# A change to a kernel

A Trainium2 kernel in raw Bass. Each change is traced through the code before it is run; then its result is given, and at the end why.

## The kernel

This version passes the check below. Parts that the changes do not touch are left out, as marked.

~~~python
from contextlib import ExitStack
import concourse.bass as bass
from concourse import mybir
F32 = mybir.dt.float32
F32R = mybir.dt.float32r
BF16 = mybir.dt.bfloat16
I32 = mybir.dt.int32
U32 = mybir.dt.uint32
ALU = mybir.AluOpType
ACT = mybir.ActivationFunctionType
AX_X = mybir.AxisListType.X
EPS = 1e-5
ROUND = 12582912.0
NOWHERE = 1048576.0
LOWEST = -3.0e38
def gnn_moe(nc, x, src, dst, gnn_w, gnn_b, gate_w, re_w1, re_b1, re_w2, re_b2, se_w1, se_b1, se_w2, se_b2, out):
    N, D = x.shape
    NE = src.shape[0]
    E, _, F = re_w1.shape
    SH = se_w1.shape[0]
    TOP = 4
    KC = D // 128
    J = 4
    P = 125
    T = N // P
    G = T // J
    GN = P * J
    NB = NE // P
    K = 5
    NS = NB // K
    SB = K * P
    MC = E * F // 128
    SF = SH * F
    SH0 = 128 - SF
    LN = 13
    XS = 4
# ... lines 37 to 42 left out
    with ctx:
        def sb(name, shape, dt=F32, scope=ctx):
            return scope.enter_context(nc.sbuf_tensor(name, shape, dt))
        def sem(name):
            return ctx.enter_context(nc.semaphore(name))
        ps = ctx.enter_context(nc.psum_tensor("ps", [128, 8, 512], F32))
        in_place = ExitStack()
        low_rows = [sb(f"low_rows{i}", [128, J, D], F32R, in_place) for i in range(XS)]
        in_place.close()
        x_tile = [sb(f"x_tile{i}", [128, J, D]) for i in range(XS)]
        b1 = sb("b1", [128, MC + 1])
        ident = sb("ident", [128, 128])
        expert_of = sb("expert_of", [128, MC, 128], F32R)
        neg_half = sb("neg_half", [128, NB])
        half, inv_128, eps4, zero4 = sb("half", [128, J]), sb("inv_128", [128, J]), sb("eps4", [128, J]), sb("zero4", [128, J])
        dis, dis2x2 = sb("dis", [128, T]), sb("dis2x2", [128, T])
        s_node = sb("s_node", [128, T])
        table_row = sb("table_row", [128, T], U32)
        gb, w_sum, beta = sb("gb", [128, KC]), sb("w_sum", [128, KC]), sb("beta", [128, KC])
        early = ExitStack()
        at_src = sb("at_src", [128, NE], F32, early)
        a_src = sb("a_src", [128, NB, P], BF16, early)
        b_src = sb("b_src", [128, NB, T], BF16, early)
        a_dst16 = sb("a_dst16", [128, NB, P], BF16, early)
        picked = sb("picked", [128, NB, T], F32, early)
# ... lines 68 to 73 left out
        quot = sb("quot", [128, 2, NB], F32, early)
        quot_r = sb("quot_r", [128, 2, NB], F32, early)
        rest = sb("rest", [128, 2, NB], F32, early)
        deg = sb("deg", [128, T], F32, early)
# ... lines 78 to 85 stand in the diff
        not_before = sb("not_before", [128, SB], F32, early)
        node_f = sb("node_f", [128, 2, NB], F32, early)
        node_u = sb("node_u", [128, 2, NB], U32, early)
        deg_src = sb("deg_src", [128, NB], F32, early)
        dis_src = sb("dis_src", [128, NB], F32, early)
        degree = sb("degree", [128, T], F32, early)
        dis2 = sb("dis2", [128, T], F32, early)
# ... lines 93 to 95 left out
        kept = sb("kept", [128, NS, T], F32, early)
        newest = sb("newest", [128, NS, T], F32, early)
        no_edge = sb("no_edge", [128, T], F32, early)
        prior_f = sb("prior_f", [128, 2, NB], F32, early)
        prior_row = sb("prior_row", [128, NB], U32, early)
        with ExitStack() as in_place:
            low_more = sb("low_more", [128, NB - XS * J, D], F32R, in_place)
        x_more = sb("x_more", [128, NB - XS * J, D], F32, early)
        e_hi = sb("e_hi", [128, 2, K, D], F32R, early)
        same = sb("same", [128, 2, (K * (K + 1) // 2) * P], F32R, early)
        sums = sb("sums", [128, 2, K, D], F32, early)
# ... lines 107 to 132 stand in the diff
        st2, sc2 = sb("st2", [128, J, 6]), sb("sc2", [128, LN, J])
        lg = sb("lg", [128, J, E + TOP])
        top8 = sb("top8", [128, J, 8])
        left = sb("left", [128, J, E + TOP])
# ... lines 137 to 142 stand in the diff
        deg_counted, deg_ready, deg_looked, deg_src_ready = (
            sem("deg_counted"), sem("deg_ready"), sem("deg_looked"), sem("deg_src_ready"))
        same_ready, last_ready, last_spread, newest_ready = (
            sem("same_ready"), sem("last_ready"), sem("last_spread"), sem("newest_ready"))
# ... lines 147 to 153 stand in the diff
        e_stats_ready, e_mv_ready, e_scalars, e_normed = sem("e_stats_ready"), sem("e_mv_ready"), sem("e_scalars"), sem("e_normed")
        e_split_hi, e_split_lo, e_summed = sem("e_split_hi"), sem("e_split_lo"), sem("e_summed")
        prior_clear, prior_in, sum_ready, table_in = sem("prior_clear"), sem("prior_in"), sem("sum_ready"), sem("table_in")
        x_loaded = [sem(f"x_loaded{i}") for i in range(XS)]
        stored = [sem(f"stored{i}") for i in range(XS)]
        u_zeroed, u_in, idx_copied = sem("u_zeroed"), sem("u_in"), sem("idx_copied")
        st1_done, ln1_done = sem("st1_done"), sem("ln1_done")
        z_scaled, z_ready, z_turned = sem("z_scaled"), sem("z_ready"), sem("z_turned")
        zT_hi_ok, zT_lo_ok = sem("zT_hi_ok"), sem("zT_lo_ok")
        gnn_done, x1_done = sem("gnn_done"), sem("x1_done")
        st2_done, ln2_done = sem("st2_done"), sem("ln2_done")
        xn_ready, xn_turned = sem("xn_ready"), sem("xn_turned")
        xT_hi_ok, xT_lo_ok = sem("xT_hi_ok"), sem("xT_lo_ok")
        ffn1_done, act_done = sem("ffn1_done"), sem("act_done")
        lg_turned, gated, tanh_done = sem("lg_turned"), sem("gated"), sem("tanh_done")
        comb_turned, h_hi_ok, h_lo_ok = sem("comb_turned"), sem("h_hi_ok"), sem("h_lo_ok")
        spread, weighed = sem("spread"), sem("weighed")
        ffn2_done, out_ready = sem("ffn2_done"), sem("out_ready")
# ... lines 172 to 177 left out
        W_BANK = [6, 7, 6, 7]
# ... lines 179 to 182 left out
        def f32(ap):
            return ap.bitcast(F32)
# ... lines 185 to 195 left out
        def edge_rows(b):
            return x_tile[b // J][0:P, b % J, :] if b < XS * J else x_more[0:P, b - XS * J, :]
# ... lines 198 to 204 left out
        block = ctx.enter_context(nc.Block())
        @block.sync
        def _(sp):
            sp.dma_start(idx_rows[:, 0, :], src.rearrange("(b q) -> b q", q=P)).then_inc(idx_in, 16)
# ... lines 209 to 219 stand in the diff
                             re_w1[:, rows, :].rearrange("e p f -> p e f")).then_inc(w1_in, 16)
                sp.dma_start(w1_n[:, c, MC, SH0:128].rearrange("p (j f) -> p j f", f=F),
                             se_w1[:, rows, :].rearrange("j p f -> p j f")).then_inc(w1_in, 16)
            def write_sums(s):
                for b0, b1_ in ((0, 3), (3, K)):
                    sp.wait_ge(sum_ready, K * s + b1_)
                    rows_v = table[(K * s + b0) * P:(K * s + b1_) * P, :].rearrange("(i q) d -> q i d", q=P)
                    for rows in (slice(0, HALF), slice(HALF, P)):
                        sp.dma_start(rows_v[rows, :, :], sums[rows, s % 2, b0:b1_, :]).then_inc(table_in, 16)
            def load(k, u):
                g, slot, rnd = steps(k, u)
                after(sp, stored[slot], 32 * rnd)
                for rows in (slice(0, HALF), slice(HALF, P)):
                    sp.dma_start(x_tile[slot][rows, :, :].rearrange("p j d -> p (j d)"),
                                 x_v[rows, bass.ds(g * J * D, J * D)]).then_inc(x_loaded[slot], 16)
            def store(k, u):
                g, slot, rnd = steps(k, u)
                sp.wait_ge(out_ready, J * (g + 1))
                for rows in (slice(0, HALF), slice(HALF, P)):
                    sp.dma_start(out_v[rows, bass.ds(g * J * D, J * D)],
                                 x_tile[slot][rows, :, :].rearrange("p j d -> p (j d)")).then_inc(stored[slot], 16)
            def first():
                for s in range(NS):
# ... lines 243 to 250 stand in the diff
                        sp.dma_start(w2_n[0:E, MC, :], re_b2).then_inc(w2_in, 16)
                        sp.dma_start(w2_n[E:E + SH, MC, :], se_b2).then_inc(w2_in, 16)
                        sp.dma_start(w2_n[SH0:128, MC, :], se_w2.rearrange("j f d -> (j f) d")).then_inc(w2_in, 16)
            def body(k, u):
# ... lines 255 to 257 left out
            with sp.Fori(0, (G - XS) // XS) as k:
# ... lines 259 to 262 left out
            for slot in range(XS):
                sp.wait_ge(stored[slot], 32 * len(range(slot, G, XS)))
        @block.gpsimd
        def _(pool):
            gp = nc.gpsimd
            gp.memset(ident[:, :], 0.0).then_inc(consts, 1)
            gp.memset(expert_f[:, :, :], 0.0).then_inc(consts, 1)
            gp.memset(not_before[:, :], 1.0).then_inc(consts, 1)
            gp.memset(neg_half[:, :], -0.5).then_inc(consts, 1)
            gp.iota(row_iota[:, :], [[1, 128]], base=0, channel_multiplier=0).then_inc(consts, 1)
            gp.iota(edge_row[:, :], [[P, NB]], base=1, channel_multiplier=1).then_inc(consts, 1)
            gp.memset(half[:, :], 0.5).then_inc(consts, 1)
            gp.memset(inv_128[:, :], 4.0 / D).then_inc(consts, 1)
            gp.memset(eps4[:, :], 4.0 * EPS).then_inc(consts, 1)
            gp.memset(zero4[:, :], 0.0).then_inc(consts, 1)
# ... lines 278 to 287 left out
            gp.tensor_copy(expert_of[:, :, :], expert_f[:, :, :]).then_inc(consts, 1)
# ... lines 289 to 292 left out
            def edge_scalars(s):
# ... lines 294 to 296 left out
                gp.tensor_scalar(e_sc[0:P, 0, cols], e_mv[0:P, cols, 1], EPS, None, ALU.add).then_inc(e_scalars, 1)
                pool.wait_ge(e_scalars, at + 1)
                pool.wait_ge(deg_src_ready, 2 * (s + 1))
                gp.tensor_tensor(e_sc[0:P, 1, cols], e_sc[0:P, 0, cols], deg_src[0:P, cols], ALU.mult).then_inc(e_scalars, 1)
                pool.wait_ge(e_scalars, at + 2)
                gp.tensor_tensor(e_sc[0:P, 2, cols], e_sc[0:P, 1, cols], neg_half[0:P, cols], ALU.pow).then_inc(e_scalars, 1)
                pool.wait_ge(e_scalars, at + 3)
                gp.tensor_tensor(e_sc[0:P, 3, cols], e_sc[0:P, 2, cols], e_mv[0:P, cols, 0], ALU.mult).then_inc(e_scalars, 1)
                pool.wait_ge(e_scalars, at + 4)
                gp.tensor_scalar(e_sc[0:P, 4, cols], e_sc[0:P, 3, cols], -1.0, None, ALU.mult).then_inc(e_scalars, 1)
            def clear_prior(s):
                if s >= 2:
                    pool.wait_ge(table_in, 64 * (s - 1))
                gp.memset(sums[0:P, s % 2, :, :], 0.0).then_inc(prior_clear, 1)
            def gather_prior(s):
                pool.wait_ge(prior_clear, s)
                pool.wait_ge(prior_rows, 4 * s)
                pool.wait_ge(table_in, 64 * s)
                for i in range(K):
                    gp.indirect_dma_start(sums[0:P, s % 2, i, :], None, table[0:s * SB, :],
                                          bass.IndirectOffsetOnAxis(prior_row[0:P, K * s + i:K * s + i + 1], 0),
                                          bounds_check=s * SB - 1, oob_is_err=False).then_inc(prior_in, 16)
            def dis_quarter(n):
                cols = slice(n * NB, (n + 1) * NB)
                gp.tensor_tensor(dis[0:P, cols], degree[0:P, cols], neg_half[0:P, :], ALU.pow).then_inc(dis_ready, 1)
            pool.wait_ge(node_ready, 3)
            for b in range(3 * K):
                gather_edges(b)
            edge_scalars(0)
            for b in range(3 * K, NB):
# ... lines 327 to 343 stand in the diff
                tt(t[0:P, 1, :], stats[0:P, :, 1], stats[0:P, :, 4], ALU.subtract).then_inc(done, 1)
                tt(t[0:P, 2, :], stats[0:P, :, 2], stats[0:P, :, 5], ALU.add).then_inc(done, 1)
                pool.wait_ge(done, at + 3)
                tt(t[0:P, 3, :], t[0:P, 1, :], t[0:P, 1, :], ALU.mult).then_inc(done, 1)
                tt(t[0:P, 4, :], t[0:P, 2, :], inv_128[0:P, :], ALU.mult).then_inc(done, 1)
                tt(t[0:P, 5, :], t[0:P, 0, :], half[0:P, :], ALU.mult).then_inc(done, 1)
# ... lines 350 to 354 left out
                tt(t[0:P, 8, :], t[0:P, 7, :], neg_half[0:P, 0:J], ALU.pow).then_inc(done, 1)
            def ln1(k, u):
# ... lines 357 to 360 left out
                pool.wait_ge(st1_done, J * (g + 1))
                half_rstd(st1, sc1, ln1_done, at)
                pool.wait_ge(ln1_done, at + 9)
                gp.tensor_tensor(sc1[0:P, 9, :], sc1[0:P, 8, :], dis2x2[0:P, cols], ALU.mult).then_inc(ln1_done, 1)
                pool.wait_ge(ln1_done, at + 10)
                gp.tensor_tensor(sc1[0:P, 10, :], sc1[0:P, 9, :], sc1[0:P, 5, :], ALU.mult).then_inc(ln1_done, 1)
                pool.wait_ge(ln1_done, at + 11)
                pool.wait_ge(idx_copied, g + 1)
# ... lines 369 to 380 stand in the diff
                                          bounds_check=table_end, oob_is_err=False).then_inc(u_in, 16)
            def ln2(k, u):
                g, _, _ = steps(k, u)
# ... lines 384 to 388 left out
                gp.tensor_tensor(sc2[0:P, 9, :], sc2[0:P, 8, :], sc2[0:P, 8, :], ALU.add).then_inc(ln2_done, 1)
                pool.wait_ge(ln2_done, at + 10)
                gp.tensor_tensor(sc2[0:P, 10, :], sc2[0:P, 9, :], sc2[0:P, 5, :], ALU.mult).then_inc(ln2_done, 1)
# ... lines 392 to 401 stand in the diff
                fetch(k, u + 2)
                ln2(k, u + 1)
            def last(k, u):
# ... lines 405 to 408 left out
        def _(act):
            sc = nc.scalar
            def turn_evacuate(n, bank):
                act.wait_ge(at_turned, n + 1)
# ... lines 413 to 423 stand in the diff
                    act.wait_ge(e_normed, b + 1)
                    sc.activation(e_hi[0:P, s % 2, b - K * s, :], edge_rows(b), ACT.Copy).then_inc(e_split_hi, 1)
            for n in range(5):
                turn_evacuate(n, 3 + n)
            act.wait_ge(hot_ready, 3)
# ... lines 429 to 450 stand in the diff
                g, slot, _ = steps(k, u)
                act.wait_ge(ln1_done, LN * (g + 1))
                for j in range(J):
                    after(act, z_turned, J * (g - 1) + j + 1)
                    sc.activation(z_tile[0:P, j, :], x_tile[slot][0:P, j, :], ACT.Identity,
                                  bias=sc1[0:P, 11, j:j + 1], scale=sc1[0:P, 9, j:j + 1]).then_inc(z_scaled, 1)
            def scale2(k, u):
                g, slot, _ = steps(k, u)
                act.wait_ge(ln2_done, (LN - 1) * (g + 1))
                for j in range(J):
                    after(act, xn_turned, J * (g - 1) + j + 1)
                    sc.activation(xn_tile[0:P, j, :], x_tile[slot][0:P, j, :], ACT.Identity,
                                  bias=sc2[0:P, 11, j:j + 1], scale=sc2[0:P, 9, j:j + 1]).then_inc(xn_ready, 1)
            def z_hi(k, u, j):
                g, _, _ = steps(k, u)
                act.wait_ge(z_turned, J * g + j + 1)
                sc.activation(zT_hi[:, j, :, :].rearrange("p c q -> p (c q)"), ps[:, TR[j % 2], 0:KC * P],
                              ACT.Copy).then_inc(zT_hi_ok, 1)
            def xn_hi(k, u, j):
                g, _, _ = steps(k, u)
                act.wait_ge(xn_turned, J * g + j + 1)
                sc.activation(xT_hi[:, :, j, :], ps[:, TR[j % 2], 0:KC * P].rearrange("p (c q) -> p c q", q=P),
                              ACT.Copy).then_inc(xT_hi_ok, 1)
            def gelu(k, u, m):
# ... lines 475 to 477 left out
                sc.activation(hid[:, m, :], ps[:, BANK[1 + m], 0:GN], ACT.Gelu, bias=b1[:, m:m + 1]).then_inc(act_done, 1)
            def h_high(k, u, m):
                g, _, _ = steps(k, u)
                act.wait_ge(weighed, J * g + m + 1)
                sc.activation(h_hi[:, m, :], hid[:, m, :], ACT.Copy).then_inc(h_hi_ok, 1)
# ... lines 483 to 496 left out
            def body(k, u, more=2):
# ... lines 498 to 500 left out
                sc.activation(logits_f[0:E, :], ps[0:E, BANK[0], 0:GN], ACT.Copy).then_inc(act_done, 1)
                after(act, h_lo_ok, 6 * (g - 1) + 1)
                sc.activation(hid[SH0:128, MC, :], ps[SH0:128, BANK[0], 0:GN], ACT.Gelu,
                              bias=b1[SH0:128, MC:MC + 1]).then_inc(act_done, 1)
                act.wait_ge(act_done, 6 * g + 2)
                sc.activation(h_hi[SH0:128, MC, :], hid[SH0:128, MC, :], ACT.Copy).then_inc(h_hi_ok, 1)
# ... lines 507 to 533 left out
        def _(dve):
# ... lines 535 to 567 left out
            def edge_same(s):
                if s >= 2:
                    dve.wait_ge(e_summed, K * (s - 1))
                for i in range(K):
                    b, first, w = K * s + i, same_cols(i, i).start, (K - i) * P
                    v.scalar_tensor_tensor(out=same[0:P, s % 2, first:first + w], in0=dst_bc[0:P, b * P:b * P + w],
                                           scalar=node_f[0:P, 1, b:b + 1], in1=not_before[0:P, 0:w], op0=ALU.is_equal,
                                           op1=ALU.mult, accum_out=matches[0:P, b:b + 1]).then_inc(same_ready, 1)
            def edge_last(s):
                cols = slice(K * s, K * (s + 1))
                dve.wait_ge(same_ready, K * (s + 1))
                v.scalar_tensor_tensor(out=last_row[0:P, cols], in0=matches[0:P, cols], scalar=1.0, in1=edge_row[0:P, cols],
                                       op0=ALU.is_equal, op1=ALU.mult).then_inc(last_ready, 1)
                dve.wait_ge(last_ready, 2 * s + 1)
                v.tensor_tensor(b_last[0:P, cols, :], b_dst[0:P, cols, :], spread_over(last_row, s), ALU.mult).then_inc(last_ready, 1)
            def edge_newest(s):
                here = ps[0:P, 5, s * T:(s + 1) * T]
                dve.wait_ge(last_spread, s + 1)
                if s == 0:
                    v.tensor_copy(newest[0:P, 0, :], here).then_inc(newest_ready, 1)
                    return
                dve.wait_ge(newest_ready, 2 * s - 1)
                v.scalar_tensor_tensor(out=kept[0:P, s, :], in0=here, scalar=0.0, in1=newest[0:P, s - 1, :],
                                       op0=ALU.is_equal, op1=ALU.mult).then_inc(newest_ready, 1)
                dve.wait_ge(newest_ready, 2 * s)
                v.tensor_tensor(newest[0:P, s, :], here, kept[0:P, s, :], ALU.add).then_inc(newest_ready, 1)
            def prior_pick(s):
                cols = slice(K * s, K * (s + 1))
                at = 4 * (s - 1)
                dve.wait_ge(prior_looked, s)
                v.tensor_tensor(b_prior[0:P, cols, :], ps[0:P, 6 + (s - 1) % 2, 0:K * T].rearrange("p (b t) -> p b t", t=T),
                                b_dst[0:P, cols, :], ALU.mult).then_inc(prior_rows, 1)
                dve.wait_ge(prior_rows, at + 1)
                v.tensor_reduce(prior_f[0:P, 0, cols], b_prior[0:P, cols, :], AX_X, ALU.add).then_inc(prior_rows, 1)
                dve.wait_ge(prior_rows, at + 2)
                v.tensor_scalar(prior_f[0:P, 1, cols], prior_f[0:P, 0, cols], 0.0, NOWHERE, ALU.is_equal, ALU.mult).then_inc(prior_rows, 1)
                dve.wait_ge(prior_rows, at + 3)
                v.scalar_tensor_tensor(out=prior_row[0:P, cols], in0=prior_f[0:P, 0, cols], scalar=-1.0,
                                       in1=prior_f[0:P, 1, cols], op0=ALU.add, op1=ALU.add).then_inc(prior_rows, 1)
            def deg_pick(s):
                cols = slice(K * s, K * (s + 1))
                dve.wait_ge(deg_looked, s + 1)
                v.tensor_tensor(picked[0:P, cols, :], ps[0:P, s, 0:K * T].rearrange("p (b t) -> p b t", t=T),
                                b_src[0:P, cols, :], ALU.mult).then_inc(deg_src_ready, 1)
                dve.wait_ge(deg_src_ready, 2 * s + 1)
                v.tensor_reduce(deg_src[0:P, cols], picked[0:P, cols, :], AX_X, ALU.add).then_inc(deg_src_ready, 1)
            def edge_stats(s):
                dve.wait_ge(xe_in[s], 16 * K)
                for b in range(K * s, K * (s + 1)):
                    v.bn_stats(e_stats[0:P, b, :], edge_rows(b)).then_inc(e_stats_ready, 1)
# ... lines 618 to 620 left out
            def edge_lo(s):
                for b in range(K * s, K * (s + 1)):
                    dve.wait_ge(e_split_hi, b + 1)
                    v.tensor_tensor(low_edge_rows(b), edge_rows(b), f32(e_hi[0:P, s % 2, b - K * s, :]),
                                    ALU.subtract).then_inc(e_split_lo, 1)
            def edge_add(s):
                dve.wait_ge(prior_in, 16 * K * s)
                for i in range(K):
                    dve.wait_ge(e_summed, K * s + i + 1)
                    v.tensor_tensor(sums[0:P, s % 2, i, :], ps[0:P, i, :], sums[0:P, s % 2, i, :], ALU.add).then_inc(sum_ready, 1)
            dve.wait_ge(bc_in, 16)
            dve.wait_ge(consts, 12)
            edge_same(0)
            edge_last(0)
# ... lines 635 to 641 stand in the diff
            dve.wait_ge(deg_src_ready, 2 * NS)
            dve.wait_ge(consts, 14)
# ... lines 644 to 651 stand in the diff
            edge_newest(1)
# ... lines 653 to 693 stand in the diff
            v.tensor_tensor(dis2x2[0:P, :], dis2[0:P, :], dis2[0:P, :], ALU.add).then_inc(s_ready, 1)
# ... lines 695 to 712 stand in the diff
                after(dve, ln1_done, LN * g)
                for j in range(J):
                    v.bn_stats(st1[0:P, j, :], x_tile[slot][0:P, j, :]).then_inc(st1_done, 1)
            def add_edges(k, u):
                g, _, _ = steps(k, u)
                dve.wait_ge(u_in, 64 * (g + 1))
                for j in range(J):
                    dve.wait_ge(z_scaled, J * g + j + 1)
                    v.scalar_tensor_tensor(out=z_tile[0:P, j, :], in0=u_tile[0:P, j, :], scalar=sc1[0:P, 12, j:j + 1],
                                           in1=z_tile[0:P, j, :], op0=ALU.mult, op1=ALU.add).then_inc(z_ready, 1)
            def z_low(k, u, j):
                g, _, _ = steps(k, u)
                dve.wait_ge(zT_hi_ok, J * g + j + 1)
                hi = zT_hi[:, j, :, :].rearrange("p c q -> p (c q)")
                v.tensor_tensor(zT_lo[:, j, :, :].rearrange("p c q -> p (c q)"), ps[:, TR[j % 2], 0:KC * P], f32(hi),
                                ALU.subtract).then_inc(zT_lo_ok, 1)
            def xn_low(k, u, j):
                g, _, _ = steps(k, u)
                dve.wait_ge(xT_hi_ok, J * g + j + 1)
                v.tensor_tensor(xT_lo[:, :, j, :], ps[:, TR[j % 2], 0:KC * P].rearrange("p (c q) -> p c q", q=P),
                                f32(xT_hi[:, :, j, :]), ALU.subtract).then_inc(xT_lo_ok, 1)
            def residual1(k, u, j):
                g, slot, _ = steps(k, u)
                x_j = x_tile[slot][0:P, j, :]
# ... lines 737 to 742 left out
                v.bn_stats(st2[0:P, j, :], x_j).then_inc(st2_done, 1)
# ... lines 744 to 748 left out
            def weigh(k, u, m):
# ... lines 750 to 752 left out
                v.tensor_tensor(hid[:, m, :], ps[:, SPREAD[m % 2], 0:GN], hid[:, m, :], ALU.mult).then_inc(weighed, 1)
            def h_low(k, u, m):
                g, _, _ = steps(k, u)
                dve.wait_ge(h_hi_ok, 6 * g + 3 + m)
                v.tensor_tensor(h_lo[:, m, :], hid[:, m, :], f32(h_hi[:, m, :]), ALU.subtract).then_inc(h_lo_ok, 1)
            def wide(col):
                return col.unsqueeze(2).to_broadcast((P, J, E))
            def gate_probs(k, u):
# ... lines 761 to 764 left out
                v.tensor_copy(lg[0:P, :, 0:E], ps[0:P, SMALL, :].rearrange("p (j e) -> p j e", e=128)[:, :, 0:E]).then_inc(gated, 1)
                dve.wait_ge(gated, at + 1)
                v.tensor_reduce(gs[0:P, 4, :], lg[0:P, :, 0:E], AX_X, ALU.max).then_inc(gated, 1)
                for j in range(J):
                    v.max(top8[0:P, j, :], lg[0:P, j, 0:E]).then_inc(gated, 1)
                dve.wait_ge(gated, at + 6)
                v.tensor_tensor(gt[0:P, 0], lg[0:P, :, 0:E], wide(gs[0:P, 4, :]), ALU.subtract).then_inc(gated, 1)
                v.memset(top8[0:P, :, TOP:8], LOWEST).then_inc(gated, 1)
            def gate_combine(k, u):
# ... lines 774 to 776 left out
                v.tensor_scalar(gt[0:P, 2], gt[0:P, 1], -1.0, 1.0, ALU.mult, ALU.add).then_inc(gated, 1)
# ... lines 778 to 780 left out
                v.scalar_tensor_tensor(out=gt[0:P, 4], in0=gt[0:P, 1], scalar=1.0, in1=gt[0:P, 3],
                                       op0=ALU.add, op1=ALU.mult).then_inc(gated, 1)
# ... lines 783 to 787 left out
                v.scalar_tensor_tensor(out=gt[0:P, 5], in0=gt[0:P, 4], scalar=-1.0, in1=wide(gs[0:P, 1, :]),
                                       op0=ALU.add, op1=ALU.mult).then_inc(gated, 1)
                for j in range(J):
                    v.match_replace(left[0:P, j, :], top8[0:P, j, :], lg[0:P, j, :], -LOWEST).then_inc(gated, 1)
                dve.wait_ge(tanh_done, 2 * g + 2)
                v.tensor_scalar(gt[0:P, 7], gt[0:P, 6], -1.0, 1.0, ALU.mult, ALU.add).then_inc(gated, 1)
# ... lines 794 to 796 left out
                v.scalar_tensor_tensor(out=gt[0:P, 9], in0=gt[0:P, 6], scalar=1.0, in1=gt[0:P, 8],
                                       op0=ALU.add, op1=ALU.mult).then_inc(gated, 1)
                dve.wait_ge(gated, at + 21)
                v.scalar_tensor_tensor(out=gt[0:P, 10], in0=left[0:P, :, 0:E], scalar=-LOWEST, in1=gt[0:P, 9],
                                       op0=ALU.is_equal, op1=ALU.mult).then_inc(gated, 1)
                dve.wait_ge(gated, at + 22)
                v.tensor_reduce(gs[0:P, 2, :], gt[0:P, 10], AX_X, ALU.add).then_inc(gated, 1)
                dve.wait_ge(gated, at + 23)
                v.reciprocal(gs[0:P, 3, :], gs[0:P, 2, :]).then_inc(gated, 1)
# ... lines 806 to 812 stand in the diff
                stats1(0, 1)
                for j in range(J):
                    residual1(0, 0, j)
# ... lines 816 to 820 left out
            def body(k, u, more=2):
                g, _, _ = steps(k, u)
                if more == 2:
                    stats1(k, u + 2)
                gate_probs(k, u)
                dve.wait_ge(h_hi_ok, 6 * g + 1)
                v.tensor_tensor(h_lo[SH0:128, MC, :], hid[SH0:128, MC, :], f32(h_hi[SH0:128, MC, :]),
                                ALU.subtract).then_inc(h_lo_ok, 1)
# ... lines 829 to 834 left out
                v.tensor_tensor(h_lo[0:E + SH, MC, :], ps[0:E + SH, SMALL, 0:GN], f32(h_hi[0:E + SH, MC, :]),
                                ALU.subtract).then_inc(h_lo_ok, 1)
# ... lines 837 to 870 left out
        def _(pe):
# ... lines 872 to 903 left out
            def spread_last(s):
                if s == 0:
                    pe.wait_ge(at_ready, 9)
                    pe.wait_ge(a_dst_ready, 1)
                pe.wait_ge(last_ready, 2 * s + 2)
                for i in range(K):
                    b = K * s + i
                    op = t.matmul(ps[0:P, 5, s * T:(s + 1) * T], a_dst[0:P, b, :], b_last[0:P, b, :], start=i == 0, stop=i == K - 1)
                op.then_inc(last_spread, 1)
            def look_prior(s):
                pe.wait_ge(newest_ready, 2 * s - 1)
                if s == 1:
                    pe.wait_ge(at_ready, 10)
                if s == 3:
                    pe.wait_ge(prior_rows, 1)
                for i in range(K):
                    b = K * s + i
                    op = t.matmul(ps[0:P, 6 + (s - 1) % 2, i * T:(i + 1) * T], at_dst[0:P, b * P:(b + 1) * P],
                                  newest[0:P, s - 1, :], start=True, stop=True)
                op.then_inc(prior_looked, 1)
            def sum_edges(s):
                for i in range(K):
                    pe.wait_ge(same_ready, K * s + i + 1)
                    pe.wait_ge(e_split_lo, K * s + i + 1)
                    if s:
                        pe.wait_ge(sum_ready, K * (s - 1) + i + 1)
                    elif i < NS:
                        pe.wait_ge(deg_src_ready, 2 * i + 1)
                    for i2 in range(i + 1):
                        for low in range(2):
                            rhs = low_edge_rows(K * s + i2) if low else e_hi[0:P, s % 2, i2, :]
# ... lines 935 to 964 stand in the diff
                if j >= 2:
                    pe.wait_ge(zT_lo_ok, J * g + j - 1)
                else:
                    after(pe, xT_lo_ok, J * (g - 2) + j + 3)
                for c in range(KC):
                    op = t.transpose(ps[:, TR[j % 2], c * P:(c + 1) * P], z_tile[0:P, j, c * 128:(c + 1) * 128],
                                     ident[0:P, 0:P])
                op.then_inc(z_turned, 1)
            def turn_xn(k, u, j, more):
# ... lines 974 to 979 left out
                for c in range(KC):
                    op = t.transpose(ps[:, TR[j % 2], c * P:(c + 1) * P], xn_tile[0:P, j, c * 128:(c + 1) * 128],
                                     ident[0:P, 0:P])
# ... lines 983 to 1017 left out
            def ffn2(k, u, j, more):
# ... lines 1019 to 1025 left out
                for m in order:
# ... lines 1027 to 1029 left out
                    for lhs, rhs in passes(h_hi, h_lo, w2_hi, w2_lo):
# ... lines 1031 to 1034 left out
            def turn_logits(k, u):
# ... lines 1036 to 1038 left out
                for j in range(J):
                    op = t.transpose(ps[0:P, SMALL, j * 128:(j + 1) * 128], logits_f[:, j * P:(j + 1) * P], ident[:, :])
                op.then_inc(lg_turned, 1)
            def turn_comb(k, u):
                g, _, _ = steps(k, u)
                pe.wait_ge(gated, GATE * (g + 1))
                for j in range(J):
                    op = t.transpose(ps[0:E + SH, SMALL, j * P:(j + 1) * P], comb[0:P, j, :], ident[0:P, 0:P])
                op.then_inc(comb_turned, 1)
            def spread_comb(k, u, m):
# ... lines 1049 to 1053 left out
                else:
                    after(pe, weighed, J * (g - 1) + m + 3)
                for n, part in enumerate((h_hi, h_lo)):
                    op = t.matmul(ps[:, SPREAD[m % 2], 0:GN], expert_of[:, m, :], part[:, MC, :], start=n == 0, stop=n == 1)
# ... lines 1058 to 1064 stand in the diff
                    gnn(0, 0, j, steady=False)
                for j in range(J):
                    turn_z(0, 1, j)
                for j in range(J):
# ... lines 1069 to 1125 left out
~~~

## The check

Each version is built for the chip and then run in the instruction-level simulator with its race detector on. The run must end, and the outputs must be finite and agree with the reference within bounds. A version can fail by a data race, a semaphore race, a deadlock, NaN or inf, wrong values, a read of memory that it has not written, or a refusal by the build. The simulator fills memory that was never written with NaN and refuses most reads of bytes that still belong to an earlier tile.

## Change 1, to the kernel above

~~~diff
--- before.py
+++ after.py
@@ -78,8 +78,8 @@
         filler = sb("filler", [128, 320], F32, early)
         at_dst = sb("at_dst", [128, NE], F32, early)
         a_dst = sb("a_dst", [128, NB, P], F32, early)
+        b_norm = sb("b_norm", [128, NB, T], F32, early)
         b_dst = sb("b_dst", [128, NB, T], F32, early)
-        b_norm = sb("b_norm", [128, NB, T], F32, early)
         b_last = sb("b_last", [128, NB, T], F32, early)
         b_prior = sb("b_prior", [128, NB, T], F32, early)
         dst_bc = sb("dst_bc", [128, NE], I32, early)
@@ -107,26 +107,18 @@
         e_stats = sb("e_stats", [128, NB, 6], F32, early)
         e_mv = sb("e_mv", [128, NB, 2], F32, early)
         e_sc = sb("e_sc", [128, 5, NB], F32, early)
+        wn = sb("wn", [128, KC, D], F32, early)
+        gate_n = sb("gate_n", [E, D], F32, early)
         early.close()
         wg_lo = sb("wg_lo", [128, KC, D], F32R)
         with ExitStack() as as_read:
             w1_n = sb("w1_n", [128, KC, MC + 1, 128], F32, as_read)
         w1_lo = sb("w1_lo", [128, KC, MC + 1, 128], F32R)
-        with ExitStack() as as_read:
-            wn = sb("wn", [128, KC, D], F32, as_read)
-            gate_n = sb("gate_n", [E, D], F32, as_read)
         w1_hi = sb("w1_hi", [128, KC, MC + 1, 128], F32R)
         wg_hi = sb("wg_hi", [128, KC, D], F32R)
         with ExitStack() as as_read:
             w2_n = sb("w2_n", [128, MC + 1, D], F32, as_read)
         w2_lo, w2_hi = sb("w2_lo", [128, MC + 1, D], F32R), sb("w2_hi", [128, MC + 1, D], F32R)
-        u_tile = sb("u_tile", [128, J, D])
-        z_tile = sb("z_tile", [128, J, D])
-        zT_hi, zT_lo = sb("zT_hi", [128, J, KC, P], F32R), sb("zT_lo", [128, J, KC, P], F32R)
-        xn_tile = sb("xn_tile", [128, J, D])
-        xT_hi, xT_lo = sb("xT_hi", [128, KC, J, P], F32R), sb("xT_lo", [128, KC, J, P], F32R)
-        hid = sb("hid", [128, MC + 1, GN])
-        h_hi, h_lo = sb("h_hi", [128, MC + 1, GN], F32R), sb("h_lo", [128, MC + 1, GN], F32R)
         logits_f = sb("logits_f", [128, GN])
         row_idx = sb("row_idx", [128, J], U32)
         st1, sc1 = sb("st1", [128, J, 6]), sb("sc1", [128, LN, J])
@@ -137,6 +129,13 @@
         gt = sb("gt", [128, 12, J, E])
         gs = sb("gs", [128, 5, J])
         comb = sb("comb", [128, J, E + SH])
+        u_tile = sb("u_tile", [128, J, D])
+        z_tile = sb("z_tile", [128, J, D])
+        zT_hi, zT_lo = sb("zT_hi", [128, J, KC, P], F32R), sb("zT_lo", [128, J, KC, P], F32R)
+        xn_tile = sb("xn_tile", [128, J, D])
+        xT_hi, xT_lo = sb("xT_hi", [128, KC, J, P], F32R), sb("xT_lo", [128, KC, J, P], F32R)
+        hid = sb("hid", [128, MC + 1, GN])
+        h_hi, h_lo = sb("h_hi", [128, MC + 1, GN], F32R), sb("h_lo", [128, MC + 1, GN], F32R)
         idx_in, bc_in, w_in, w1_in, w2_in = sem("idx_in"), sem("bc_in"), sem("w_in"), sem("w1_in"), sem("w2_in")
         consts, copied, idx_turned, node_ready = sem("consts"), sem("copied"), sem("idx_turned"), sem("node_ready")
         hot_ready, at_turned, at_ready, a_dst_ready = sem("hot_ready"), sem("at_turned"), sem("at_ready"), sem("a_dst_ready")
@@ -147,7 +146,7 @@
         prior_looked, prior_rows, rows_ready = sem("prior_looked"), sem("prior_rows"), sem("rows_ready")
         dis_src_ready, dis_ready, b_norm_ready, s_summed, s_ready = (
             sem("dis_src_ready"), sem("dis_ready"), sem("b_norm_ready"), sem("s_summed"), sem("s_ready"))
-        w1_clear, w2_clear, b1_clear = sem("w1_clear"), sem("w2_clear"), sem("b1_clear")
+        main_free, w1_clear, w2_clear, b1_clear = sem("main_free"), sem("w1_clear"), sem("w2_clear"), sem("b1_clear")
         wsum_ready, w_biased, w_turned, w_hi, w_lo, gate_in, halved, cleared = (
             sem("wsum_ready"), sem("w_biased"), sem("w_turned"), sem("w_hi"), sem("w_lo"), sem("gate_in"), sem("halved"), sem("cleared"))
         xe_in = [sem(f"xe_in{s}") for s in range(NS)]
@@ -209,11 +208,12 @@
             sp.dma_start(idx_rows[:, 1, :], dst.rearrange("(b q) -> b q", q=P)).then_inc(idx_in, 16)
             sp.dma_start(dst_bc[0:P, :], dst.rearrange("(a e) -> a e", a=1).to_broadcast((P, NE))).then_inc(bc_in, 16)
             sp.dma_start(b1[:, 0:MC], re_b1.rearrange("(m a) f -> (a f) m", m=MC), allow_slow_non_contiguous=True).then_inc(w_in, 16)
+            sp.dma_start(wn[:, :, :], gnn_w.rearrange("(c p) i -> p c i", p=128)).then_inc(w_in, 16)
+            sp.dma_start(gate_n[:, :], gate_w).then_inc(w_in, 16)
+            sp.dma_start(gb[:, :], gnn_b.rearrange("(c p) -> p c", p=128), allow_slow_non_contiguous=True).then_inc(w_in, 16)
             sp.wait_ge(b1_clear, 1)
             sp.dma_start(b1[SH0:128, MC:MC + 1], se_b1.rearrange("j (f a) -> (j f) a", a=1), allow_slow_non_contiguous=True).then_inc(w_in, 16)
             sp.wait_ge(w1_clear, 1)
-            sp.dma_start(wn[:, :, :], gnn_w.rearrange("(c p) i -> p c i", p=128)).then_inc(w_in, 16)
-            sp.dma_start(gate_n[:, :], gate_w).then_inc(w_in, 16)
             for c in range(KC):
                 rows = slice(c * 128, (c + 1) * 128)
                 sp.dma_start(w1_n[:, c, 0:MC, :].rearrange("p m (a f) -> p (m a) f", f=F),
@@ -243,8 +243,6 @@
                     write_sums(s)
                     sp.wait_ge(e_summed, K * (s + 1))
                     load(0, s)
-                    if s == 0:
-                        sp.dma_start(gb[:, :], gnn_b.rearrange("(c p) -> p c", p=128), allow_slow_non_contiguous=True).then_inc(w_in, 16)
                     if s == NS - 2:
                         sp.wait_ge(w2_clear, 1)
                         sp.dma_start(w2_n[:, 0:MC, :], re_w2.rearrange("(m a) f d -> (a f) m d", m=MC)).then_inc(w2_in, 16)
@@ -327,17 +325,18 @@
                 gather_edges(b)
             edge_scalars(1)
             clear_prior(1)
+            gp.tensor_tensor(dis_src[0:P, :], deg_src[0:P, :], neg_half[0:P, :], ALU.pow).then_inc(dis_src_ready, 1)
             edge_scalars(2)
             gather_prior(1)
             clear_prior(2)
             edge_scalars(3)
-            gp.tensor_tensor(dis_src[0:P, :], deg_src[0:P, :], neg_half[0:P, :], ALU.pow).then_inc(dis_src_ready, 1)
+            dis_quarter(0)
             gather_prior(2)
             clear_prior(3)
-            dis_quarter(0)
+            dis_quarter(1)
+            dis_quarter(2)
             gather_prior(3)
-            for n in range(1, T // NB):
-                dis_quarter(n)
+            dis_quarter(3)
             def half_rstd(stats, t, done, at):
                 tt = gp.tensor_tensor
                 tt(t[0:P, 0, :], stats[0:P, :, 1], stats[0:P, :, 4], ALU.add).then_inc(done, 1)
@@ -369,12 +368,14 @@
                 pool.wait_ge(u_zeroed, g + 1)
                 gp.tensor_tensor(sc1[0:P, 11, :], s_node[0:P, cols], sc1[0:P, 10, :], ALU.subtract).then_inc(ln1_done, 1)
                 gp.tensor_tensor(sc1[0:P, 12, :], dis[0:P, cols], zero4[0:P, :], ALU.add).then_inc(ln1_done, 1)
-            def fetch(k, u):
+            def fetch(k, u, table_full=True):
                 g, _, _ = steps(k, u)
                 after(pool, z_ready, J * g)
                 gp.tensor_copy(row_idx[0:P, :], table_row[0:P, bass.ds(g * J, J)]).then_inc(idx_copied, 1)
                 gp.memset(u_tile[0:P, :, :], 0.0).then_inc(u_zeroed, 1)
                 ln1(k, u)
+                if not table_full:
+                    pool.wait_ge(table_in, 64 * NS)
                 for j in range(J):
                     gp.indirect_dma_start(u_tile[0:P, j, :], None, table,
                                           bass.IndirectOffsetOnAxis(row_idx[0:P, j:j + 1], 0),
@@ -392,10 +393,10 @@
                 pool.wait_ge(ln2_done, at + 11)
                 gp.tensor_tensor(sc2[0:P, 11, :], zero4[0:P, :], sc2[0:P, 10, :], ALU.subtract).then_inc(ln2_done, 1)
             def first():
-                pool.wait_ge(table_in, 64 * NS)
                 pool.wait_ge(rows_ready, 2)
+                pool.wait_ge(main_free, 1)
                 pool.wait_ge(s_ready, 4)
-                fetch(0, 0)
+                fetch(0, 0, table_full=False)
                 fetch(0, 1)
                 ln2(0, 0)
             def body(k, u):
@@ -413,11 +414,12 @@
                 at = at_src if n < 5 else at_dst
                 cols = slice(n % 5 * GN, (n % 5 + 1) * GN)
                 sc.activation(at[0:P, cols], ps[0:P, bank, 0:GN], ACT.Copy).then_inc(at_ready, 1)
-            def split_hi_edges(s):
+            def normalise(s):
                 act.wait_ge(e_scalars, 5 * (s + 1))
                 for b in range(K * s, K * (s + 1)):
                     sc.activation(edge_rows(b), edge_rows(b), ACT.Identity,
                                   bias=e_sc[0:P, 4, b:b + 1], scale=e_sc[0:P, 2, b:b + 1]).then_inc(e_normed, 1)
+            def high(s):
                 if s >= 2:
                     act.wait_ge(e_summed, K * (s - 1))
                 for b in range(K * s, K * (s + 1)):
@@ -429,22 +431,29 @@
             sc.activation(a_dst[0:P, :, :], a_dst16[0:P, :, :], ACT.Copy).then_inc(a_dst_ready, 1)
             for n in range(5, 10):
                 turn_evacuate(n, 5 + (n - 5) % 3)
-            split_hi_edges(0)
-            split_hi_edges(1)
+            normalise(0)
+            high(0)
+            normalise(1)
             for i in range(K):
                 act.wait_ge(e_summed, i + 1)
                 sc.activation(sums[0:P, 0, i, :], ps[0:P, i, :], ACT.Copy).then_inc(sum_ready, 1)
-            split_hi_edges(2)
+            high(1)
+            normalise(2)
+            high(2)
             act.wait_ge(wsum_ready, 3)
             for c in range(KC):
                 sc.activation(wn[:, c, :], wn[:, c, :], ACT.Identity, bias=beta[:, c:c + 1]).then_inc(w_biased, 1)
-            split_hi_edges(3)
-            for c in range(KC):
-                act.wait_ge(w_turned, c + 1)
+            normalise(3)
+            high(3)
+            def wg_high(c):
+                act.wait_ge(w_turned, c + 2)
                 sc.activation(wg_hi[:, c, :], ps[:, W_BANK[c], :], ACT.Copy).then_inc(w_hi, 1)
-            act.wait_ge(w_turned, KC + 1)
+            wg_high(0)
+            wg_high(1)
             act.wait_ge(gate_in, 1)
             sc.activation(w1_hi[:, :, :, :], w1_n[:, :, :, :], ACT.Copy).then_inc(w_hi, 1)
+            wg_high(2)
+            wg_high(3)
             act.wait_ge(halved, 1)
             sc.activation(w2_hi[:, :, :], w2_n[:, :, :], ACT.Copy).then_inc(w_hi, 1)
             def scale1(k, u):
@@ -635,7 +644,9 @@
             edge_stats(0)
             for s in range(NS):
                 deg_pick(s)
+            edge_newest(0)
             edge_stats(1)
+            edge_lo(0)
             edge_same(1)
             dve.wait_ge(at_ready, 6)
             dve.wait_ge(a_dst_ready, 1)
@@ -644,8 +655,6 @@
             dve.wait_ge(at_turned, 10)
             v.memset(w1_n[:, :, MC, E:SH0], 0.0).then_inc(w1_clear, 1)
             edge_last(1)
-            edge_newest(0)
-            edge_lo(0)
             prior_pick(1)
             edge_stats(2)
             edge_lo(1)
@@ -653,41 +662,33 @@
             edge_same(2)
             edge_last(2)
             prior_pick(2)
+            dve.wait_ge(dis_src_ready, 1)
+            v.tensor_tensor(b_norm[0:P], b_dst[0:P], dis_src[0:P, :].unsqueeze(2).to_broadcast((P, NB, T)), ALU.mult).then_inc(b_norm_ready, 1)
+            edge_add(1)
             edge_stats(3)
+            edge_lo(2)
             dve.wait_ge(w_in, 80)
             v.tensor_reduce(w_sum[:, :], wn[:, :, :], AX_X, ALU.add).then_inc(wsum_ready, 1)
             dve.wait_ge(wsum_ready, 1)
             v.tensor_tensor(w_sum[:, :], gb[:, :], w_sum[:, :], ALU.subtract).then_inc(wsum_ready, 1)
             dve.wait_ge(wsum_ready, 2)
             v.tensor_scalar(beta[:, :], w_sum[:, :], 1.0 / D, None, ALU.mult).then_inc(wsum_ready, 1)
-            edge_add(1)
-            edge_lo(2)
             edge_newest(2)
             edge_same(3)
             edge_last(3)
+            edge_add(2)
             prior_pick(3)
-            edge_add(2)
             edge_newest(3)
+            dve.wait_ge(prior_looked, NS - 1)
+            dve.wait_ge(last_spread, NS)
+            dve.wait_ge(s_summed, 1)
+            v.memset(w2_n[0:SH0, MC, :], 0.0).then_inc(w2_clear, 1)
             edge_lo(3)
-            dve.wait_ge(dis_src_ready, 1)
-            v.tensor_tensor(b_norm[0:P], b_dst[0:P], dis_src[0:P, :].unsqueeze(2).to_broadcast((P, NB, T)), ALU.mult).then_inc(b_norm_ready, 1)
             dve.wait_ge(newest_ready, 2 * NS - 1)
             v.tensor_scalar(no_edge[0:P, :], newest[0:P, NS - 1, :], 0.0, NOWHERE, ALU.is_equal, ALU.mult).then_inc(rows_ready, 1)
             dve.wait_ge(rows_ready, 1)
             v.scalar_tensor_tensor(out=table_row[0:P, :], in0=newest[0:P, NS - 1, :], scalar=-1.0, in1=no_edge[0:P, :],
                                    op0=ALU.add, op1=ALU.add).then_inc(rows_ready, 1)
-            dve.wait_ge(prior_rows, 4 * (NS - 1))
-            dve.wait_ge(s_summed, 1)
-            v.memset(w2_n[0:SH0, MC, :], 0.0).then_inc(w2_clear, 1)
-            for c in range(KC):
-                dve.wait_ge(w_hi, c + 1)
-                v.tensor_tensor(wg_lo[:, c, :], ps[:, W_BANK[c], :], f32(wg_hi[:, c, :]), ALU.subtract).then_inc(w_lo, 1)
-            dve.wait_ge(w_turned, KC + 1)
-            dve.wait_ge(w1_in, 16 * 2 * KC)
-            v.tensor_copy(w1_n[:, :, MC, 0:E], ps[:, 7, 0:KC * E].rearrange("p (c e) -> p c e", e=E)).then_inc(gate_in, 1)
-            dve.wait_ge(w_hi, KC + 1)
-            v.tensor_tensor(w1_lo[:, :, :, :], w1_n[:, :, :, :], f32(w1_hi[:, :, :, :]), ALU.subtract).then_inc(w_lo, 1)
-            edge_add(3)
             dve.wait_ge(dis_ready, T // NB)
             v.tensor_tensor(dis2[0:P, :], dis[0:P, :], dis[0:P, :], ALU.mult).then_inc(s_ready, 1)
             dve.wait_ge(s_ready, 1)
@@ -695,18 +696,35 @@
             v.tensor_tensor(kept[0:P, 0, :], ps[0:P, 5, NS * T:(NS + 1) * T], dis[0:P, :], ALU.mult).then_inc(s_ready, 1)
             dve.wait_ge(s_ready, 3)
             v.tensor_tensor(s_node[0:P, :], kept[0:P, 0, :], dis2[0:P, :], ALU.add).then_inc(s_ready, 1)
+            dve.wait_ge(s_summed, 1)
+            dve.wait_ge(prior_rows, 4 * (NS - 1))
+            v.memset(lg[0:P, :, E:E + TOP], LOWEST).then_inc(main_free, 1)
+            def wg_low(c):
+                dve.wait_ge(w_hi, c + 1 if c < 2 else c + 2)
+                v.tensor_tensor(wg_lo[:, c, :], ps[:, W_BANK[c], :], f32(wg_hi[:, c, :]), ALU.subtract).then_inc(w_lo, 1)
+            dve.wait_ge(w_turned, 1)
+            dve.wait_ge(w1_in, 16 * 2 * KC)
+            v.tensor_copy(w1_n[:, :, MC, 0:E], ps[:, 5, 400:400 + KC * E].rearrange("p (c e) -> p c e", e=E)).then_inc(gate_in, 1)
+            wg_low(0)
+            wg_low(1)
+            dve.wait_ge(x_loaded[0], 32)
+            for j in range(J):
+                v.bn_stats(st1[0:P, j, :], x_tile[0][0:P, j, :]).then_inc(st1_done, 1)
+            edge_add(3)
+            dve.wait_ge(w_hi, 3)
+            v.tensor_tensor(w1_lo[:, :, :, :], w1_n[:, :, :, :], f32(w1_hi[:, :, :, :]), ALU.subtract).then_inc(w_lo, 1)
+            wg_low(2)
+            wg_low(3)
             dve.wait_ge(w2_in, 64)
             v.tensor_scalar(w2_n[SH0:128, MC, :], w2_n[SH0:128, MC, :], 1.0 / SH, None, ALU.mult).then_inc(halved, 1)
             dve.wait_ge(w_hi, KC + 2)
             v.tensor_tensor(w2_lo[:, :, :], w2_n[:, :, :], f32(w2_hi[:, :, :]), ALU.subtract).then_inc(w_lo, 1)
             dve.wait_ge(table_in, 64 * NS)
-            dve.wait_ge(s_ready, 4)
             v.memset(f32(h_hi[:, MC, :]), 0.0).then_inc(cleared, 1)
             v.memset(f32(h_lo[:, MC, :]), 0.0).then_inc(cleared, 1)
-            v.memset(lg[0:P, :, E:E + TOP], LOWEST).then_inc(cleared, 1)
             v.memset(logits_f[:, :], 0.0).then_inc(cleared, 1)
             v.memset(comb[0:P, :, E:E + SH], 1.0 / SH).then_inc(cleared, 1)
-            dve.wait_ge(cleared, 5)
+            dve.wait_ge(cleared, 4)
             def stats1(k, u):
                 g, slot, rnd = steps(k, u)
                 dve.wait_ge(x_loaded[slot], 32 * (rnd + 1))
@@ -806,7 +824,6 @@
                 dve.wait_ge(gated, at + 24)
                 v.tensor_tensor(comb[0:P, :, 0:E], gt[0:P, 10], wide(gs[0:P, 3, :]), ALU.mult).then_inc(gated, 1)
             def first():
-                stats1(0, 0)
                 add_edges(0, 0)
                 for j in range(J):
                     z_low(0, 0, j)
@@ -935,30 +952,36 @@
                             op = t.matmul(ps[0:P, i, :], same[0:P, s % 2, same_cols(i2, i)], rhs,
                                           start=i2 == 0 and not low, stop=i2 == i and low == 1)
                     op.then_inc(e_summed, 1)
+            def turn_w(c):
+                for o in range(KC):
+                    op = t.transpose(ps[:, W_BANK[c], o * 128:(o + 1) * 128], wn[:, o, c * 128:(c + 1) * 128], ident[:, :])
+                op.then_inc(w_turned, 1)
             spread_last(0)
-            for s in range(NS):
-                if s + 1 < NS:
-                    look_prior(s + 1)
-                sum_edges(s)
-                if s + 1 < NS:
-                    spread_last(s + 1)
+            look_prior(1)
+            sum_edges(0)
+            spread_last(1)
+            look_prior(2)
+            sum_edges(1)
             pe.wait_ge(b_norm_ready, 1)
             for b in range(NB):
                 op = t.matmul(ps[0:P, 5, NS * T:(NS + 1) * T], a_dst[0:P, b, :], b_norm[0:P, b, :], start=b == 0, stop=b == NB - 1)
             op.then_inc(s_summed, 1)
+            spread_last(2)
+            sum_edges(2)
+            look_prior(3)
             pe.wait_ge(w_biased, KC)
+            pe.wait_ge(newest_ready, 5)
             for c in range(KC):
-                if c >= 2:
-                    pe.wait_ge(w_lo, c - 1)
-                else:
-                    pe.wait_ge(prior_rows, 4 * (NS - 1))
-                for o in range(KC):
-                    op = t.transpose(ps[:, W_BANK[c], o * 128:(o + 1) * 128], wn[:, o, c * 128:(c + 1) * 128], ident[:, :])
-                op.then_inc(w_turned, 1)
-            pe.wait_ge(w_lo, KC)
-            for c in range(KC):
-                op = t.transpose(ps[:, 7, c * E:(c + 1) * E], gate_n[:, c * 128:(c + 1) * 128], ident[0:E, 0:E])
+                op = t.transpose(ps[:, 5, 400 + c * E:400 + (c + 1) * E], gate_n[:, c * 128:(c + 1) * 128], ident[0:E, 0:E])
             op.then_inc(w_turned, 1)
+            spread_last(3)
+            pe.wait_ge(prior_rows, 4 * (NS - 2) + 1)
+            turn_w(0)
+            turn_w(1)
+            sum_edges(3)
+            for c in (2, 3):
+                pe.wait_ge(w_lo, c - 1)
+                turn_w(c)
             def turn_z(k, u, j):
                 g, _, _ = steps(k, u)
                 pe.wait_ge(z_ready, J * g + j + 1)
@@ -1058,7 +1081,7 @@
                 op.then_inc(spread, 1)
             def first():
                 pe.wait_ge(w_lo, KC + 2)
-                pe.wait_ge(cleared, 5)
+                pe.wait_ge(cleared, 4)
                 for j in range(J):
                     turn_z(0, 0, j)
                 for j in range(J):
~~~

### Trace

1. Hunks in order.
- Lines 78-85: `b_norm` and `b_dst` swap addresses.
- Lines 107-132: `wn`, `gate_n` move into `early`, after `e_sc`. `u_tile` to `h_lo` move behind `comb`, so the small tiles from `logits_f` to `comb` follow `w2_hi`.
- New semaphore `main_free`.
- SP: the `wn`, `gate_n`, `gb` loads go first, without `w1_clear`; all increment `w_in`.
- Pool: `dis_src` and `dis_quarter` move earlier; the `table_in` wait moves into `fetch`; `first` waits on `main_free`.
- ACT: `split_hi_edges` becomes `normalise` and `high`; `wg_high` waits `w_turned >= c + 2`; the `w1_hi` copy sits between `wg_high(1)` and `wg_high(2)`.
- DVE: edge steps reordered; `w2_n` memset, `lg` memset and the first `bn_stats` move earlier; gate read from bank 5, column 400; `cleared` total 4.
- PE: loop unrolled; `s_summed` matmul, gate transposes (bank 5) and `turn_w(0..1)` move earlier.

2. Sizes. `turn_evacuate` runs five times for `at_src` over GN = 500 columns, so NE = 2500, NB = 20, NS = 4. `ps[0:P, i, :]` adds to a D-wide row, so D = 512, KC = 4. `dis_quarter(0..3)` gives T = 80. The `spread` and `weighed` counts give MC = 4.

3. `w_in`. Five DMAs before (b1, b1, wn, gate_n, gb) and five after: 80, matching `dve.wait_ge(w_in, 80)`. PE reads `gate_n` after `w_biased >= 4`, which follows `wsum_ready >= 3`, which follows that wait.

4. Space. `early` grows by 8192 + 2048 bytes. The printed early tiles sum to about 133,000 bytes, the fixed tiles to about 37,500; lines 68-73 and 93-95 are left out, so no total can be formed. Apart from `wn` and `gate_n`, the main layout holds the same tiles as before.

5. Aliasing, offsets from the start of `early`. Main: `wg_lo` 0-8192, `w1_n`/`w1_lo` to 18432, `w1_hi` to 28672, `wg_hi` to 36864, `w2_n`/`w2_lo` 36864-47104, `w2_hi` to 57344, small tiles about 57344-64250, then `u_tile` 8192 bytes. Early: `at_src` 0-10000, `a_src` to 15000, `b_src` to 18200, `a_dst16` to 23200, `picked` to 29600, then unknown H, about 800, `filler` 1280. `at_dst` starts near 31700 + H; `a_dst` follows at +10000, `b_norm` at +20000, `b_dst` at +26400, `b_last` at +32800, `b_prior` at +39200. H is not printed.

6. Does the `w2_n` memset (bytes 45056-47104) or its later load hit a live tile? The range lies in `at_dst`/`a_dst` for H below about 5100. Their readers are `look_prior`, `spread_last` and the `s_summed` matmul; the memset waits `prior_looked >= 3`, `last_spread >= 4`, `s_summed >= 1`, one for each.

7. `wg_hi` (28672-36864) over `picked` and, for H below about 5100, `at_dst`: `wg_high(0)` waits `w_turned >= 2`, raised by `turn_w(0)`, which PE issues after `look_prior(3)`; matmuls complete in program order. `picked` was finished at `deg_src_ready >= 8`. `w1_hi` and `wg_lo` cover tiles dead since the degree stage, but for `a_dst16` under `w1_hi`, whose last readers DVE waited for with `a_dst_ready >= 1` and `at_turned >= 10`.

8. Small tiles and `u_tile` over `b_norm`, `b_dst`, `b_last`, perhaps the start of `b_prior`. Last readers: `s_summed` (b_norm), `prior_pick(3)` (b_dst, b_prior), `spread_last(3)` (b_last). The `lg` memset follows waits on `s_summed >= 1`, `prior_rows >= 12` and the earlier `last_spread >= 4`. Pool writes `row_idx`, `u_tile`, `sc1` after `main_free >= 1`. The `st1` writes follow on DVE behind the same waits. `u_tile` ends near 72450; `sums`, `same`, `x_more` lie far above, beyond `dst_bc`. `z_tile` (to about 80600) is written by `scale1(0,0)` after `ln1_done`, no longer behind `table_in`; it reaches `b_prior`, for small H `dst_bc`, and stops short of `not_before` at +55600 = 87300 + H. `edge_same(3)` completed under `same_ready >= 20` in `edge_last(3)`. `zT_hi` waits behind `z_ready`, which needs `u_in`, hence `table_in >= 256`.

9. `dis_src` pow has no wait of its own. `edge_scalars(1)` waits only `deg_src_ready >= 4`, while the pow reads all 20 columns and needs 8. Is there a chain? The head of `edge_scalars` is left out, but it reads `e_mv` of stage 1, written in `edge_stats(1)`, which DVE issues after `deg_pick(3)`. The last reduce of `deg_pick(3)` increments on completion with no wait before `edge_stats(1)`; the DVE queue is strict FIFO by the Trainium skill, PSUM — Partial Sum Buffer, so a later DVE completion stands after it. This is the thinnest link so far.

10. `dis_quarter(0)` follows `edge_scalars(3)`; `degree` was written long before.

11. Bank 5. PE order: `spread_last(0)`, `(1)`, `s_summed` group (columns 320-399), `spread_last(2)`, gate (400 to 400 + 4E), `spread_last(3)`. Groups never interleave, so cleared bits harm nothing and data stay. Ordering against DVE reads of the bank:
- `spread_last(1)` waits `last_ready >= 4`; `look_prior(1)` already waited `newest_ready >= 1`.
- `s_summed` follows `look_prior(2)`, `newest_ready >= 3`: `edge_newest(1)` done.
- Gate waits `newest_ready >= 5`: `edge_newest(2)` done.
- `edge_newest(2)` waits `last_spread >= 3`, after `s_summed` in PE order.
- `edge_newest(3)`, `kept` and gate copy come after `last_spread >= 4`, the last PE write.

12. Banks 6, 7. `look_prior(3)` writes bank 6 after `prior_rows >= 1`. `turn_w(0)` waits `prior_rows >= 9`, the PSUM read of `prior_pick(3)` (at = 8); bank 7's read was count 5. `turn_w(2)` waits `w_lo >= 1` (`wg_low(0)`), `turn_w(3)` `w_lo >= 2`; each `wg_low` waited on its ACT copy.

13. Counts. `w_turned`: gate 1, `turn_w` 2-5, matching `c + 2`. `w_hi`: wg0 1, wg1 2, w1 3, wg2 4, wg3 5, w2 6; `wg_low` waits 1, 2, 4, 5; `w1_lo` waits 3; `w2_lo` waits 6. `w_lo` total 6 = `KC + 2`. `cleared` 4. `st1_done` still gets 4 for group 0.

14. `high(1)` after the `sums` copies: `e_split_hi` order unchanged. `high(2)` waits `e_summed >= 5`. `edge_same(3)` waits `e_summed >= 10` before reusing slot 1.

15. Deadlock run. DVE `edge_newest(0)` needs `spread_last(0)`: `at_ready >= 9`, `last_ready >= 2`. Evacuations 5-8 use banks 5-7 and need no later DVE step in printed lines, but PE's transposes (lines 872-903) are left out. `edge_lo(0)` needs `high(0)`, after all evacuations and `edge_scalars(0)`. The `dis_src` wait on DVE: Pool needs only `edge_scalars(1)`. `edge_add(1)` needs `gather_prior(1)`, after `edge_scalars(2)` (stats 2 done), `prior_rows >= 4`, `table_in >= 64` from ACT copies. SP reaches `write_sums(0)` after `w1_clear`, set before. `sum_edges(2)` needs `edge_add(1)` and `edge_lo(2)`, both before `edge_newest(2)`. `edge_same(3)` satisfied. `edge_add(2)` needs `sum_edges(2)` and `gather_prior(2)`, after `edge_scalars(3)`; available. `prior_pick(3)` needs `look_prior(3)`. `edge_newest(3)` needs gate, hence `w_biased`: ACT after `high(2)`, available. `edge_lo(3)` needs `high(3)`. DVE's `dis_ready >= 4` needs `gather_prior(3)` issued: `table_in >= 192` needs `write_sums(2)`, after `load(0,1)` and `sum_ready >= 15`. At s = 2 SP waits `e_summed >= 15` and `w2_clear`, both earlier. `sum_edges(3)` follows `turn_w(1)`, `edge_add(3)` follows `wg_low(1)`, which needs only `w_hi >= 2`. No cycle.

16. Weighing. All counts agree and no cycle appears. Possible faults, none certain: the `dis_src` read (step 9), closed only through the `e_mv` wait and DVE order, and early writes to `u_tile`/`z_tile` over early tiles, closed by `pool.wait_ge(main_free, 1)` for the printed layout. The forecast is a pass, with a data race as the residual risk.

Verdict before the run: it passes the check (chance of passing: 62 in 100).

### Result

The version passed the check.

## Why change 1 passed

A near version failed with a data race:

~~~text
PsumBankConflict: PSUM bank conflict (core 0): DVE READ(ps) and the earlier PE WRITE(ps) both use PSUM bank 5, partitions 0-31, and nothing orders them: the earlier instruction is PE instruction #187 and engine DVE is only synchronized with PE instructions through #167.
Prior Instruction I-3792 :  PE Matmult out=[dt.float32@ps_set+2880:[[4096, 125], [1, 80]]] in=[dt.float32@b_norm_set+1520:[[1600, 125], [1, 80]], dt.float32@a_dst_set+2375:[[2500, 125], [1, 125]]] start_tensor_calc=False stop_tensor_calc=True tile_size=(128, 128) tile_position=(0, 0)  update:S[s_summed]++1
[cut]
~~~

From that version to this one:

~~~diff
--- before.py
+++ after.py
@@ -963,16 +963,17 @@
             look_prior(2)
             sum_edges(1)
-            spread_last(2)
             pe.wait_ge(b_norm_ready, 1)
             for b in range(NB):
                 op = t.matmul(ps[0:P, 5, NS * T:(NS + 1) * T], a_dst[0:P, b, :], b_norm[0:P, b, :], start=b == 0, stop=b == NB - 1)
             op.then_inc(s_summed, 1)
+            spread_last(2)
             sum_edges(2)
             look_prior(3)
-            spread_last(3)
             pe.wait_ge(w_biased, KC)
+            pe.wait_ge(newest_ready, 5)
             for c in range(KC):
                 op = t.transpose(ps[:, 5, 400 + c * E:400 + (c + 1) * E], gate_n[:, c * 128:(c + 1) * 128], ident[0:E, 0:E])
             op.then_inc(w_turned, 1)
+            spread_last(3)
             pe.wait_ge(prior_rows, 4 * (NS - 2) + 1)
             turn_w(0)
~~~

The tightest place is PSUM bank 5. The change moves the `s_summed` group and the gate transposes in among the `spread_last` writes while DVE reads that bank in `edge_newest`. The rule comes from the Trainium skill, PSUM — Partial Sum Buffer, and the message agrees: two engines on one bank and quadrant collide even at disjoint columns.

`edge_newest(s)` waits for PE only through `dve.wait_ge(last_spread, s + 1)` (its other waits are on DVE's own `newest_ready`), so the PE order has to carry the rest. Matmuls complete in program order. With `spread_last(2)` after `op.then_inc(s_summed, 1)`, `last_spread >= 3` also covers the `s_summed` group. With `spread_last(3)` after the gate transposes, `last_spread >= 4` covers every bank 5 write issued up to that point.

The near version issued `spread_last(2)` first. The message names I-3792, which updates `s_summed` at offset 2880 = 5 × 512 + 320, the columns from `NS * T`. DVE was synchronized through #167 and the write is #187, a gap of 20, the `NB` matmuls of that group. The reader is likely `edge_newest(2)`.

There `spread_last(3)` also preceded the gate transposes, which would leave `edge_newest(3)` unordered against them (not run). The added `pe.wait_ge(newest_ready, 5)` repeats the wait inside `look_prior(3)`. In the original kernel the `s_summed` matmuls waited on `b_norm_ready`, which DVE raised after `edge_newest(3)`.

On a chip. No chip run of this version is shown, and a pass in the simulator leaves that open.

The trace in hindsight. Step 11 decided it: "`edge_newest(2)` waits `last_spread >= 3`, after `s_summed` in PE order" is the order the near version lacked.

Step 4 is false: "printed early tiles sum to about 133,000 bytes". They sum to 159,212, and to 169,452 with `wn` and `gate_n`. With 36,820 fixed bytes that is 206,272 against roughly 212,992 usable, before the left-out tiles, so space was tighter than the trace saw. The build accepted it.

Steps 5 to 8 rested on the unprinted H, step 9 on the head of `edge_scalars`, step 10 on a guess about `degree`, step 15 on unprinted PE transposes. The pass settles these for the simulator, the `dis_src` read included.

To carry over. To carry over, when PE writes are reordered within a PSUM bank and quadrant that another engine reads at other columns, list every write to that bank and quadrant and check that each is ordered either ahead of the read, as when the reader has waited for the completion of that write or of a later matmul, or behind the read, as by a PE wait at or ahead of the write.
